# A change to a kernel

A Trainium2 kernel in raw Bass. Each change is traced through the code before it is run; then its result is given, and at the end why.

## The inputs

From the reference program:

~~~python
kernel_name = 'mk_sandwich_d2_jaxref_r4_773f9b'
~~~

The reference program's inputs, by name, type and shape:

~~~text
L0_attn_hidden_states: float32 [4, 512, 512]
L0_attn_in_proj_w: float32 [1024, 512]
L0_attn_gate_proj_w: float32 [1024, 512]
L0_attn_out_proj_w: float32 [512, 1024]
L0_attn_conv_weight: float32 [1024, 4]
L0_attn_conv_bias: float32 [1024]
L0_attn_dt_w: float32 [16, 64]
L0_attn_dt_b: float32 [16]
L0_attn_A_log: float32 [16, 64]
L0_attn_B: float32 [16, 64]
L0_attn_C: float32 [16, 64]
L0_attn_D: float32 [16, 64]
L0_ffn_gate_weight: float32 [8, 512]
L0_ffn_gate_up_weights: float32 [8, 704, 512]
L0_ffn_down_weights: float32 [8, 512, 352]
L0_ffn_shared_gate_up: float32 [1408, 512]
L0_ffn_shared_down: float32 [512, 704]
L1_attn_Wq: float32 [512, 2048]
L1_attn_Wk: float32 [512, 2048]
L1_attn_Wv: float32 [512, 2048]
L1_attn_Wa: float32 [512, 16]
L1_attn_ba: float32 [16]
L1_attn_Wb: float32 [512, 16]
L1_attn_bb: float32 [16]
L1_attn_Wg: float32 [512, 2048]
L1_attn_Wo: float32 [2048, 512]
L1_attn_qcw: float32 [2048, 4]
L1_attn_qcb: float32 [2048]
L1_attn_kcw: float32 [2048, 4]
L1_attn_kcb: float32 [2048]
L1_attn_vcw: float32 [2048, 4]
L1_attn_vcb: float32 [2048]
L1_attn_ln_w: float32 [128]
L1_attn_ln_b: float32 [128]
L1_ffn_switch_w: float32 [8, 262144]
L1_ffn_switch_b: float32 [8]
L1_ffn_w1: float32 [8, 32, 32]
L1_ffn_b1: float32 [8, 32]
L1_ffn_w2: float32 [8, 32, 32]
L1_ffn_b2: float32 [8, 32]
L1_ffn_w3: float32 [512, 512]
L1_ffn_b3: float32 [512]
~~~

## The kernel

This version passes the check below. Parts that the changes do not touch are left out, as marked.

~~~python
from contextlib import ExitStack
import concourse.bass as bass
from concourse import mybir
from concourse.alu_op_type import AluOpType as ALU
ACT = mybir.ActivationFunctionType
AX = mybir.AxisListType
F32 = mybir.dt.float32
U32 = mybir.dt.uint32
I32 = mybir.dt.int32
P = 128
DM = 512
KD = DM // P
NB = 4
SEQ = 512
TPB = SEQ // P
# ... lines 16 to 18 left out
CT = INNER // P
TAPS = 4
NE = 8
FE = 352
FT = [(0, 128), (128, 128), (256, 96)]
NSH = 2
NX = NE + NSH
# ... lines 26 to 36 left out
GATED = len(FT) - 1
UNGATED = [f for f in range(NSH * len(FT)) if f != GATED]
KEPT = [NB - 2, NB - 1]
AHEAD = 5
class Program:
    def __init__(self, nc, io):
        self.nc, self.io = nc, io
        self.lasting = ExitStack()
# ... lines 45 to 49 left out
    def swdge_sem(self, name):
        return self.lasting.enter_context(self.nc.semaphore(name))
# ... lines 52 to 59 left out
    def sb(self, stack, name, shape, dt=F32):
        return stack.enter_context(self.nc.sbuf_tensor(name, shape, dt))
    def ps(self, stack, name, shape, dt=F32):
        return stack.enter_context(self.nc.psum_tensor(name, shape, dt))
def stand(e, passed):
    e.sem_inc(passed, 1)
# ... lines 66 to 74 left out
def rstd_vector(e, ve, t, g, var, step, n):
# ... lines 76 to 80 left out
    for i in range(3):
        e.wait_ge(step, n + 4 * i + 3)
        e.tensor_tensor(t, g, g, ALU.mult).then_inc(step, 1)
        e.wait_ge(step, n + 4 * i + 4)
        e.tensor_tensor(t, t, ve, ALU.mult).then_inc(step, 1)
        e.wait_ge(step, n + 4 * i + 5)
# ... lines 87 to 93 stand in the diff
    T1 = TAPS - 1
    RS = 15
    with ExitStack() as st:
        sb = lambda n, s: pr.sb(st, "a_" + n, s)
        ps = lambda n, s: pr.ps(st, "a_ps_" + n, s)
# ... lines 99 to 113 left out
        drive = sb("drive", [P, 2, SEQ])
        skip = sb("skip", [P, 2, SEQ])
        state = sb("state", [P, 2, SEQ])
        y = sb("y", [P, TPB, DM])
# ... lines 118 to 126 stand in the diff
        first_loaded, second_loaded, out_loaded = sem("first_weights_loaded"), sem("second_weights_loaded"), sem("out_weights_loaded")
        cols_loaded, shared_loaded = sem("columns_loaded"), sem("shared_loaded")
        head_mask, dt_made, exp_made, neg_made = sem("head_mask"), sem("dt_made"), sem("exp_made"), sem("neg_made")
        pj_ready, gt_ready, dt_ready, yo_ready = sem("pj_ready"), sem("gt_ready"), sem("dt_ready"), sem("yo_ready")
        tap_done = sem("tap_done")
        conv_step = sem("conv_step")
        gt_free = sem("gt_free")
        silu_done = sem("silu_done")
        soft_step = sem("soft_step")
        pos_done = sem("pos_done")
# ... lines 137 to 152 left out
        def _(e):
# ... lines 154 to 163 left out
            e.dma_start(s_gu0[:, :, 0:2 * FE], io["w_gu"][NE]).then_inc(shared_loaded, 16)
            e.dma_start(s_gu0[:, :, 2 * FE:2 * FE + NE], io["gate_w"]).then_inc(shared_loaded, 16)
# ... lines 166 to 176 left out
            e.wait_ge(shared_loaded, 16 * 2)
        @block.gpsimd
        def _(e):
# ... lines 180 to 196 left out
            for m in range(NB * CT):
                c = m % CT
                e.wait_ge(silu_done, m + 1)
# ... lines 200 to 203 left out
        def _(e):
            def turn_tile(i, c):
                j = i * TPB + c
                e.wait_ge(x_normed, j + 1)
                if j > 0:
                    e.wait_ge(xt_done, j)
                for k in range(KD):
                    mm = e.transpose(turned[:, k, :], yn[:, c, k * P:(k + 1) * P], con["ident"][:, :])
                mm.then_inc(turn_ready, 1)
            def turn(i):
                for c in range(TPB):
                    turn_tile(i, c)
            def project_in(m):
                b, c = m // CT, m % CT
                if m >= 2:
                    e.wait_ge(conv_step, (m - 1) * T1)
                for k in range(KD):
                    mm = e.matmul(pj[c % 2][:, :], w_in[:, k, c * P:(c + 1) * P], XT[:, b, k, :],
                                  start=(k == 0), stop=(k == KD - 1))
                mm.then_inc(pj_ready, 1)
            def project_gate(m):
# ... lines 225 to 227 left out
                for k in range(KD):
                    mm = e.matmul(gt[:, :], w_gate[:, k, c * P:(c + 1) * P], XT[:, b, k, :],
                                  start=(k == 0), stop=(k == KD - 1))
                mm.then_inc(gt_ready, 1)
            def step_size(m):
                c = m % CT
                e.wait_ge(silu_done, m + 1)
                if m >= 2:
                    e.wait_ge(pos_done, m - 1)
                e.matmul(dtp[c % 2][:, :], dt_mat[:, c, :], xc[:, c, :], start=True, stop=True).then_inc(dt_ready, 1)
            def out(b, t, lo, hi):
                if lo == 0 and b * TPB + t >= 2:
                    e.wait_ge(y_free, b * TPB + t - 1)
                for c in range(lo, hi):
# ... lines 242 to 248 left out
            turn(0)
# ... lines 250 to 254 left out
            for h in range(NH2):
# ... lines 256 to 262 left out
                if h in (1, 2):
                    project_in(m)
                    step_size(m - 1)
                    turn_tile(h, 1)
                    project_gate(m)
                    turn_tile(h, 2)
                    project_in(m + 1)
                    turn_tile(h, 3)
# ... lines 271 to 281 left out
                if b < 0:
                    turn_tile(h + 1, 0)
                    step_size(m + 2)
                else:
                    between = (lambda c: turn_tile(turned_in[h], c)) if h in turned_in else (lambda c: None)
# ... lines 287 to 289 left out
                    out(b, t, CT // 2, CT)
                    between(1)
                    step_size(m + 3)
                    out(b, t + 1, 0, CT // 2)
# ... lines 294 to 302 stand in the diff
            out(NB - 1, 3, 0, CT // 2)
# ... lines 304 to 310 stand in the diff
                            (dt_w, "dt_w"), (col_b, "col_b"), (col_c, "col_c"), (col_d, "col_d")):
                e.dma_start(t[:], io[name]).then_inc(cols_loaded, 16)
            def turn_tile(i, c):
                e.wait_ge(turn_ready, i * TPB + c + 1)
                e.activation(XT[:, i % NB, :, c * P:(c + 1) * P], turned[:, :, :], ACT.Copy).then_inc(xt_done, 1)
            def turn(i):
                for c in range(TPB):
                    turn_tile(i, c)
            def first(m):
                b, c = m // CT, m % CT
                e.wait_ge(pj_ready, m + 1)
                if m >= 2:
                    e.wait_ge(silu_done, m - 1)
                e.activation(conv[:, c % 2, :], pj[c % 2][:, :], ACT.Identity, bias=conv_b[:, c:c + 1],
# ... lines 325 to 329 left out
            def silu(m):
                c = m % CT
                e.wait_ge(conv_step, (m + 1) * T1)
# ... lines 333 to 335 left out
                e.activation(xc[:, c, :], conv[:, c % 2, :], ACT.Silu).then_inc(silu_done, 1)
            def step_size(m):
                c = m % CT
                z, s = dtp[c % 2][:, :], soft[:, c % 2, :]
# ... lines 340 to 343 left out
                e.activation(pos[:, c % 2, :], z, ACT.Relu, bias=dt_b[:, c:c + 1]).then_inc(pos_done, 1)
# ... lines 345 to 354 left out
            def take_y(b, t):
# ... lines 356 to 358 left out
                e.activation(y[:, t, :], yo[t % 2][:, :], ACT.Copy, scale=0.5).then_inc(y_free, 1)
            e.wait_ge(cols_loaded, 16 * 8)
            e.activation(exp_a[:, :], a_log[:, :], ACT.Exp).then_inc(exp_made, 1)
            turn(0)
            turned_in = {0: 1, 1: 2, 2: 3, 5: NB, 7: NB + 1}
            for h in range(NH2):
# ... lines 365 to 375 left out
                between = (lambda c: turn_tile(turned_in[h], c)) if h in turned_in else (lambda c: None)
# ... lines 377 to 424 left out
        def _(e):
# ... lines 426 to 469 left out
            def taps(m):
                c = m % CT
                e.wait_ge(tap_done, m + 1)
                for s in range(1, TAPS):
                    if s > 1:
                        e.wait_ge(conv_step, m * T1 + s - 1)
                    o = conv[:, c % 2, s:SEQ]
                    e.scalar_tensor_tensor(o, pj[c % 2][:, 0:SEQ - s], conv_w[:, c, TAPS - 1 - s:TAPS - s], o,
                                           ALU.mult, ALU.add).then_inc(conv_step, 1)
            def size(m):
                i = m % 2
                e.wait_ge(soft_step, 3 * m + 3)
                e.wait_ge(pos_done, m + 1)
# ... lines 483 to 485 left out
            def driven(m):
                c, i = m % CT, m % 2
                e.wait_ge(dt_done, m + 1)
                e.wait_ge(silu_done, m + 1)
# ... lines 490 to 622 left out
class KeptShared:
    def __init__(self, XT, s_gu0):
        tiles = XT[:, :, :, :].rearrange("p b k s -> p (b k) s")
        self.w_dn = tiles[:, NB * KD - NSH * len(FT):, :].rearrange("p (i f) d -> p i f d", i=NSH)
        gated = s_gu0[:, :, :].rearrange("p k f -> p (k f)")[:, 0:len(KEPT) * SEQ]
        self.gated = gated.rearrange("p (b s) -> p b s", b=len(KEPT))
        self.acts = tiles
    def act(self, b, f):
        j = KEPT.index(b)
        if f == GATED:
            return self.gated[:, j, :]
        return self.acts[:, j * len(UNGATED) + UNGATED.index(f), :]
class ExpertRows:
    def __init__(self, pr, stack):
# ... lines 637 to 643 stand in the diff
        sb = lambda n, s, dt=F32: pr.sb(st, "b_" + n, s, dt)
        ps = lambda n, s: pr.ps(st, "b_ps_" + n, s)
        sem = lambda n: pr.sem("b_" + n)
        shape = [P, NT, NE]
        t = route_tiles(sb, NT)
        s_gu1, s_dn = sb("s_gu1", [P, KD, 2 * FE]), sb("s_dn", [P, NSH, len(FT), DM])
        hs = [sb(f"hs{i}", [P, SEQ]) for i in range(2)]
        act = sb("act", [P, NF + NB - 1, SEQ])
        gate_rows = sb("gate_rows", [NE, NB, SEQ])
# ... lines 653 to 659 left out
        tile_i, tile_f = sb("tile_i", [P, 2, NT], I32), sb("tile_f", [P, 2, NT])
        at = sb("at", [P, 2, NT], U32)
        tile_no, passed, expert_f = sb("tile_no", [P, NS]), sb("passed", [P, NS, NE - 1]), sb("expert_f", [P, NS])
# ... lines 663 to 671 stand in the diff
        rows_copied = sem("rows_copied")
        GW = FT[GATED][1]
        others = UNGATED
        tiles_of = [(b, GATED) for b in range(NB)] + [(b, f) for b in range(NB) for f in others]
        of_batch = lambda b, lo=0, hi=NF - 1: range(NB + (NF - 1) * b + lo, NB + (NF - 1) * b + hi)
        slot = lambda b, f: NF + b - 1 if f == GATED and b > 0 else f
        prefer_made, routing_made = sem("prefer_made"), sem("routing_made")
        logits_ready, counts_ready = sem("logits_ready"), sem("counts_ready")
        route = sem("route")
# ... lines 681 to 686 left out
        g_ready, u_ready = sem("g_ready"), sem("u_ready")
        silu_done = sem("silu_done")
        act_done = sem("act_done")
        y_ready = sem("y_ready")
        y_copied = sem("y_copied")
        y_stored = [sem("y_stored0"), sem("y_stored1")]
# ... lines 693 to 695 left out
        def _(e):
            e.dma_start(s_gu1[:, :, :], io["w_gu"][NE + 1]).then_inc(s_gu_loaded, 16)
# ... lines 698 to 701 left out
            for x in range(NE):
                e.dma_start(w_gu[:, x], io["w_gu"][x]).then_inc(gu_loaded, 16)
            for b in range(NB - len(KEPT)):
                for c in range(TPB):
                    e.wait_ge(y_copied, b * TPB + c + TPB + 1)
                    e.dma_start(rows(io["y_shared"], b)[:, c, :], y[c % 2][:, :]).then_inc(y_stored[c % 2], 16)
            for s in y_stored:
                e.wait_ge(s, 16 * (NT - TPB * len(KEPT)) // 2 + 16)
            e.wait_ge(token_loaded, 16)
        @block.gpsimd
        def _(e):
            for s, k in ((route, 1), (act_done, 2), (y_ready, TPB), (y_copied, TPB), (y_stored[0], 16), (y_stored[1], 16)):
                e.sem_inc(s, k)
            e.memset(no_token[:, :], 0).then_inc(routing_made, 1)
            for x in range(NE):
                e.memset(t["prefer"][:, x:x + 1], float(NE - x)).then_inc(prefer_made, 1)
            e.memset(first_of_expert[:, :, :], 1.0).then_inc(prefer_made, 1)
            e.wait_ge(prefer_made, NE + 1)
# ... lines 720 to 735 left out
            e.dma_start(rt.token[:, :], io["slot_token"].rearrange("(p t) o -> p (t o)", p=P)).then_inc(token_loaded, 16)
            pr.clear_retired(e)
            e.wait_ge(token_loaded, 16)
            for i in range(2):
                e.tensor_copy(rows_in.one_token[i][:, :], rt.token[:, i:i + 1]).then_inc(first_copied, 1)
            for i in range(2):
                e.wait_ge(first_copied, i + 1)
                e.indirect_dma_start(rows_in.x[i][:, :], None, io["xn"].rearrange("b s d -> (b s) d"),
                                     bass.IndirectOffsetOnAxis(rows_in.one_token[i][:, :], 0)).then_inc(rows_in.loaded[i], 16)
        @block.tensor
        def _(e):
            def gate_logits(b):
                e.wait_ge(rows_copied, b + 1)
                for c in range(TPB):
                    mm = e.transpose(logits[:, b * TPB + c, :], gate_rows[:, b, c * P:(c + 1) * P], con["ident"][0:NE, 0:NE])
                if b == NB - 1:
                    mm.then_inc(logits_ready, 1)
            def counts():
                e.wait_ge(chosen, 1)
                for dst, mask in ((earlier, "before"), (in_tile, "ones")):
                    mm = e.matmul(dst, con[mask][:, :], t["key"][:, :, :], start=True, stop=True)
                mm.then_inc(counts_ready, 1)
            def up(s):
# ... lines 759 to 771 stand in the diff
                i, width = f // len(FT), FT[f % len(FT)][1]
                return e.matmul(y_ps[c][:, :], act[0:width, slot(b, f), c * P:(c + 1) * P], s_dn[0:width, i, f % len(FT), :],
                                start=(f == GATED), stop=(f == NF - 1))
            def downs(b):
                acts_before = 2 + of_batch(b)[-1]
                e.wait_ge(act_done, acts_before)
                for c in range(TPB):
                    e.wait_ge(y_copied, TPB * b + c + 1)
                    for f in [GATED] + others[:-1]:
                        down(b, c, f)
# ... lines 782 to 791 stand in the diff
            counts()
            for s in of_batch(0, 4):
                up(s)
            e.wait_ge(s_dn_loaded, 16 * NSH)
# ... lines 796 to 802 left out
        @block.scalar
        def _(e):
            def silus(of):
                for s in of:
# ... lines 807 to 816 stand in the diff
                    e.wait_ge(y_stored[c % 2], 16 * (TPB // 2 * b + c // 2) + 16)
                    e.activation(y[c % 2][:, :], y_ps[c][:, :], ACT.Copy).then_inc(y_copied, 1)
            e.preload_act_table_set("silu_and_others")
            silus(range(NB + 2))
# ... lines 821 to 831 left out
        def _(e):
            def acts(of):
                for s in of:
                    b, f = tiles_of[s]
                    width = FT[f % len(FT)][1]
                    if f == 0 and b > 0 and b not in KEPT:
                        e.wait_ge(y_ready, TPB * b + TPB)
# ... lines 839 to 845 stand in the diff
            m = softmax_front(e, logits, t, shape, route, 1)
            m = softmax_back(e, t, shape, route, m + 1)
            m = top2(e, t["score"][:, :, :], shape, t, route, m)
            e.wait_ge(route, m)
            e.tensor_tensor(t["key"][:, :, :], t["one1"][:, :, :], t["one2"][:, :, :], ALU.add).then_inc(chosen, 1)
            def of_choice(dst, table, m):
                for k, one in enumerate(("one1", "one2")):
# ... lines 853 to 855 left out
                    e.tensor_reduce(dst[:, k, :], t["rest"][:, :, :], AX.X, ALU.add).then_inc(route, 1)
                    m += 2
                return m
            m = of_choice(rt.weight, t["score"][:, :, :], m)
# ... lines 860 to 885 left out
            e.tensor_copy(rt.slot[:, :, :], slot_f[:, :, :]).then_inc(route, 1)
            e.tensor_scalar(at_f[:, :, :], slot_f[:, :, :], float(NS), None, ALU.mult).then_inc(route, 1)
            e.wait_ge(route, m + 2)
            e.tensor_scalar(tile_i[:, :, :], rt.slot[:, :, :].bitcast(I32), P.bit_length() - 1, None, ALU.arith_shift_right).then_inc(route, 1)
# ... lines 890 to 902 left out
            e.tensor_copy(rt.expert[:, :], expert_f[0:1, :]).then_inc(route, 1)
            for b in range(1, NB):
                if b == NB - 1:
                    acts(of_batch(b, 0, NF - 2))
                    for k in KEPT:
                        e.tensor_copy(kept.act(k, GATED)[0:GW, :], act[0:GW, slot(k, GATED), :]).then_inc(gated_kept, 1)
# ... lines 909 to 911 left out
def phase_moe_experts(pr, con, w_gu, gu_loaded, rt, rows_in, kept):
    nc, io = pr.nc, pr.io
    NF = len(FT)
    with ExitStack() as st:
        sb = lambda n, s, dt=F32: pr.sb(st, "x_" + n, s, dt)
        ps = lambda n, s: pr.ps(st, "x_ps_" + n, s)
# ... lines 918 to 922 left out
        hs, act, actT = two(sb, "hs", [P, FE]), two(sb, "act", [P, FE]), two(sb, "actT", [P, NF, P])
        y = two(sb, "y", [P, DM])
        g_ps, u_ps = two(ps, "g", [P, SEQ]), two(ps, "u", [P, SEQ])
        xt_ps, at_ps = ps("xt", [P, KD, P]), ps("at", [P, KD, P])
        y_ps = two(ps, "y", [P, DM])
# ... lines 928 to 932 left out
        silu_done = sem("silu_done")
        act_done = sem("act_done")
        at_ready, at_done = sem("at_ready"), sem("at_done")
        y_ready = sem("y_ready")
        y_copied = sem("y_copied")
        y_stored = [sem("y_stored0"), sem("y_stored1")]
# ... lines 939 to 948 left out
        def _(e):
            for i in range(NE):
                e.dma_start(w_dn[:, i], io["w_dn"][i]).then_inc(dn_loaded, 16)
            def store(t, par, half):
                e.wait_ge(y_copied, t + 3)
                stand(e, pr.waits_passed)
                e.dma_start(io["y_slots"][t], y[par][:, :]).then_inc(y_stored[par], 16)
            for i in range(NSH):
                e.dma_start(kept.w_dn[:, i], io["w_dn"][NE + i]).then_inc(kept_loaded, 16)
# ... lines 958 to 962 left out
        def _(e):
            for s, k in ((xt_ready, 2), (act_done, 2), (y_copied, 2), (y_stored[0], 16), (y_stored[1], 16)):
                e.sem_inc(s, k)
            def gather(t, par, half):
                e.wait_ge(xt_ready, t + 1)
                stand(e, pr.waits_passed)
                e.tensor_copy(one_token[par][:, :], rt.token[:, bass.ds(t, 1)]).then_inc(copied, 1)
# ... lines 970 to 977 left out
        def _(e):
# ... lines 979 to 983 left out
            def down(t, par):
# ... lines 985 to 987 left out
                e.wait_ge(y_copied, t + 1)
# ... lines 989 to 991 left out
                mm.then_inc(y_ready, 1)
            def tile(t, par, half):
                expert = e.value_load(rt.expert[0:1, bass.ds(t, 1)], min_val=0, max_val=NE - 1)
                e.wait_ge(xt_done, t + 1)
                e.wait_ge(act_done, t + 1)
# ... lines 997 to 1004 left out
                e.wait_ge(act_done, t + 3)
# ... lines 1006 to 1008 left out
            e.wait_ge(gu_loaded, 16 * NE)
# ... lines 1010 to 1013 left out
        def _(e):
            e.preload_act_table_set("silu_and_others")
            def copy_xT(t, par):
                e.wait_ge(xt_ready, t + 3)
                e.activation(xT[par][:, :, :], xt_ps[:, :, :], ACT.Copy).then_inc(xt_done, 1)
            def copy_y(t, par, half):
                e.wait_ge(y_ready, t + 1)
                e.wait_ge(y_stored[par], 16 * half + 16)
                e.activation(y[par][:, :], y_ps[par][:, :], ACT.Copy).then_inc(y_copied, 1)
            def tile(t, par, half):
                e.wait_ge(gu_ready, t + 1)
                e.activation(hs[par][:, :], g_ps[par][:, 0:FE], ACT.Silu).then_inc(silu_done, 1)
# ... lines 1026 to 1033 left out
        def _(e):
            def tile(t, par, half):
                e.wait_ge(gu_ready, t + 1)
                e.wait_ge(silu_done, t + 1)
                e.tensor_tensor(act[par][:, :], hs[par][:, :], u_ps[par][:, 0:FE], ALU.mult).then_inc(act_done, 1)
                e.wait_ge(at_ready, t + 1)
                for f0, n, width in ((0, NF - 1, P), (NF - 1, 1, FT[-1][1])):
                    e.tensor_copy(actT[par][0:width, f0:f0 + n, :], at_ps[0:width, f0:f0 + n, :]).then_inc(at_done, 1)
# ... lines 1042 to 1060 left out
def phase_moe_out(pr, con, XT, rt, tab, first, kept):
    nc, io = pr.nc, pr.io
    T1 = TAPS - 1
    UNITS = 3 * HG
    PJ = 3
    STAGES = 4
    with ExitStack() as st:
# ... lines 1068 to 1089 left out
        pj = [pr.ps(st, f"o_ps_pj{i}", [P, SEQ]) for i in range(PJ)]
        shared_loaded, x_loaded = [sem(f"shared_loaded{i}") for i in range(2)], [sem(f"x_loaded{i}") for i in range(2)]
# ... lines 1092 to 1102 left out
        middle_made, cum_copied, rows_ready, rows_copied, rows_stored = sem("middle_made"), sem("cum_copied"), sem("rows_ready"), sem("rows_copied"), sem("rows_stored")
        pj_ready, tap_done, conv_step, silu_done = sem("pj_ready"), sem("tap_done"), sem("conv_step"), sem("silu_done")
# ... lines 1105 to 1113 left out
        def _(e):
            def load(b):
                e.dma_start(shared[b % 2][:, :, :], rows(io["y_shared"], b)).then_inc(shared_loaded[b % 2], 16)
# ... lines 1117 to 1125 left out
            for b in range(NB):
# ... lines 1127 to 1129 left out
                e.dma_start(io["xt_d"][b], XT[:, b, :, :]).then_inc(xt_stored, 16)
# ... lines 1131 to 1151 left out
            e.wait_ge(rows_copied, 1)
# ... lines 1153 to 1160 left out
        def _(e):
            for b in range(NB):
                if b >= 2:
                    e.wait_ge(y_done, TPB * (b - 1))
                for c in range(TPB):
                    for k in range(2):
                        n = b * TPB + c
                        e.indirect_dma_start(picked[b % 2][k][:, c, :], None, io["y_slots"].rearrange("t p d -> (t p) d"),
                                             bass.IndirectOffsetOnAxis(rt.slot[:, k, n:n + 1], 0)).then_inc(picked_loaded[b % 2][c], 16)
# ... lines 1170 to 1180 left out
        def _(e):
            def down(i):
# ... lines 1183 to 1186 left out
                for f in order:
                    width = FT[f % len(FT)][1]
# ... lines 1189 to 1191 left out
            def turn(b):
                for c in range(TPB):
                    j = b * TPB + c
                    e.wait_ge(x_normed, j + 1)
                    if j >= 2:
                        e.wait_ge(xt_done, j - 1)
                    for k in range(KD):
                        mm = e.transpose(turned[c % 2][:, k, :], xn[:, c, k * P:(k + 1) * P], con["ident"][:, :])
                    mm.then_inc(turn_ready, 1)
            def gate_logits(b):
                e.wait_ge(ab_loaded, 32)
                e.wait_ge(xt_done, TPB * (b + 1))
                if b == 1:
                    e.wait_ge(z0_done, 1)
                for c in range(TPB):
                    for k in range(KD):
                        mm = e.matmul(z_ps[:, b * TPB + c, :], XT[:, b, k, c * P:(c + 1) * P], w_ab[:, k, :],
                                      start=(k == 0), stop=(k == KD - 1))
                mm.then_inc(z_ready, 1)
            def unit(u):
# ... lines 1212 to 1216 left out
                if u >= PJ:
                    e.wait_ge(conv_step, T1 * (u - PJ + 1))
# ... lines 1219 to 1259 left out
        def _(e):
            def scale(b, src, dst, mv_ready, mv, ln, rs, nb, ln_done, rstd, offset, normed):
# ... lines 1262 to 1267 left out
                for c in range(TPB):
                    e.activation(dst[:, c, :], src[:, c, :], ACT.Identity, bias=nb[:, c:c + 1], scale=rs[:, c:c + 1]).then_inc(normed, 1)
# ... lines 1270 to 1277 left out
            def take_turned(b):
                for c in range(TPB):
                    e.wait_ge(turn_ready, b * TPB + c + 1)
                    e.activation(XT[:, b, :, c * P:(c + 1) * P], turned[c % 2][:, :, :], ACT.Copy).then_inc(xt_done, 1)
# ... lines 1282 to 1288 left out
            def silu(u):
                e.wait_ge(conv_step, T1 * (u + 1))
                e.activation(dest(u), dest(u), ACT.Silu).then_inc(silu_done, 1)
            def take_down(i):
# ... lines 1293 to 1296 left out
                e.activation(first.conv[:, i % STAGES, :], pj[i % PJ][:, :], ACT.Copy).then_inc(down_copied, 1)
# ... lines 1298 to 1315 left out
            for b in range(1, NB):
# ... lines 1317 to 1326 left out
                if b == 2:
                    e.wait_ge(cum0_ready, 1)
                    e.activation(cum0, cum_ps[0][:, 0:TPB * HG], ACT.Copy).then_inc(cum0_copied, 1)
# ... lines 1330 to 1332 left out
                if b == 2:
                    e.wait_ge(row0_ready, 1)
                    e.activation(row0, cum_ps[2][0:TPB * HG, 0:P], ACT.Copy).then_inc(row0_copied, 1)
# ... lines 1336 to 1345 left out
            e.activation(cum.rearrange("p i m -> p (i m)"), cum_ps[0], ACT.Copy).then_inc(cum_copied, 1)
# ... lines 1347 to 1350 left out
            e.activation(cum_rows[:, :, :], turned[0][:, 0:2, :], ACT.Copy).then_inc(rows_copied, 1)
        @block.vector
        def _(e):
# ... lines 1354 to 1363 left out
            def sums(b):
                i = b % 2
                weight = lambda k, c: rt.weight[:, k, b * TPB + c:b * TPB + c + 1]
                e.wait_ge(shared_loaded[i], 16 * (b // 2 + 1))
# ... lines 1368 to 1382 left out
            def taps(u):
                m, h = u // HG, u % HG
                e.wait_ge(tap_done, u + 1)
                for s in range(1, TAPS):
                    if s > 1:
                        e.wait_ge(conv_step, T1 * u + s - 1)
                    o = dest(u)[:, s:SEQ]
                    e.scalar_tensor_tensor(o, pj[u % PJ][:, 0:SEQ - s], first.conv_t[0][:, m, h, TAPS - 1 - s:TAPS - s], o,
                                           ALU.mult, ALU.add).then_inc(conv_step, 1)
# ... lines 1392 to 1433 left out
            taps(UNITS - 1)
            e.wait_ge(logs_done, 2 * NG)
            e.wait_ge(cum_copied, 1)
# ... lines 1437 to 1448 stand in the diff
           ("gain", "decay_before", "decay_upto", "decay_all")}
    tab["not_yet"] = pr.sb(stack, "c_not_yet", [P, P])
    tab["G"] = pr.sb(stack, "c_G", [P, TPB, HG, P])
    tab["xs1"] = pr.sb(stack, "c_xs1", [P, KD, SEQ])
    return tab
def phase_delta(pr, con, XT, tab, given):
# ... lines 1455 to 1468 left out
    with ExitStack() as st:
        sb = lambda n, s: pr.sb(st, "c_" + n, s)
        ps = lambda n, s: pr.ps(st, "c_ps_" + n, s)
        sem = lambda n: pr.sem("c_" + n)
        w, conv_t = given.w, given.conv_t
        in_XT = [XT[:, b, :, :].rearrange("p c (h m) -> p c h m", h=HG) for b in range(NB)]
        ln_w, ln_b = sb("ln_w", [P, DH]), sb("ln_b", [P, DH])
        xs = [given.xs0, tab["xs1"]]
        heads = [given.heads, {m: sb(f"{m}T1", [P, HG, SEQ]) for m in "kq"}]
# ... lines 1478 to 1480 left out
        gain, before, upto, whole = ([tab[k][:, r // NB, r % NB] for r in range(NR)] for k in ("gain", "decay_before", "decay_upto", "decay_all"))
# ... lines 1482 to 1484 left out
        R, T = sb("R", [P, TPB, HG, P]), sb("T", [P, TPB, HG, P])
# ... lines 1486 to 1500 left out
        pj = [ps(f"pj{i}", [P, SEQ]) for i in range(2)]
        kk_ps, kq_ps, d_ps, z_ps, r_ps, t_ps = (ps(k, [P, SEQ]) for k in ("kk", "kq", "d", "z", "r", "t"))
        by_head = lambda bank: bank[:, :].rearrange("p (h m) -> p h m", h=HG)
        kk, kq, d4, z4, r4, t4 = (by_head(x) for x in (kk_ps, kq_ps, d_ps, z_ps, r_ps, t_ps))
        gate_bank = lambda xb, i: z_ps if i == 1 else pj[(xb + i) % 2]
# ... lines 1506 to 1512 left out
        bank_of = [[pj[(s + u + (u > HG + 1)) % 2] for u in range(CONVS)] for s in range(2)]
# ... lines 1514 to 1528 left out
        conv_step = sem("conv_step")
        silu_done, v_first_done = sem("silu_done"), sem("v_first_done")
# ... lines 1531 to 1564 left out
        def _(e):
# ... lines 1566 to 1569 left out
            def w_here(m, hg):
                e.wait_ge(w_loaded[m], 16 * hg + 16)
                e.sem_inc(w_ready[m], NB)
# ... lines 1573 to 1577 left out
            e.sem_inc(cum_loaded, 16)
            for i in range(2):
                e.sem_inc(xs_loaded[i], 16)
                e.sem_inc(ct_loaded[i], 16)
            for m in "kqvg":
                e.sem_inc(w_loaded[m], 16)
            for m in "kqvg":
                w_here(m, 0)
            for r in range(NR):
# ... lines 1587 to 1596 left out
                if r + 2 < NR:
                    e.wait_ge(gp_ready, TPB * r + TPB)
                    e.wait_ge(conv_step, TAP_STEPS * (CONVS * (r + 1) + 2))
# ... lines 1600 to 1634 left out
        def _(e):
            for s, k in ((conv_step, (CONVS + 2) * TAP_STEPS), (silu_done, CONVS + 4), (ot_done, 2), (ot_stored, 16),
                         (pj_ready, CONVS), (tap_done, CONVS), (cum_masked, TPB), (G_biased, TPB)):
                e.sem_inc(s, k)
# ... lines 1639 to 1693 left out
        def _(e):
            def unit(q, xb, u, halves_=(0, 1), xs_at=None, ks=None):
                for half in halves_:
                    if half == 0:
# ... lines 1698 to 1709 left out
                        elif u == HG + 3:
                            e.wait_ge(conv_step, TAP_STEPS * (CONVS * q + u))
                        else:
                            e.wait_ge(conv_step, TAP_STEPS * (CONVS * q + u + 1))
# ... lines 1714 to 1717 left out
            def gate_piece(r, xb, i, last):
                if i == 0:
# ... lines 1720 to 1722 left out
                    e.wait_ge(conv_step, TAP_STEPS * (CONVS * (r + 1) + (2 if last else 4)))
# ... lines 1724 to 1728 left out
                else:
                    e.wait_ge(g_copied, TPB * r + i - 1)
                    if i == TPB - 1 and not last:
                        e.wait_ge(conv_step, TAP_STEPS * (CONVS * (r + 1) + 5))
# ... lines 1733 to 1735 left out
            def out_part(n, of):
                for h in of:
                    if h == 0:
                        e.wait_ge(ahead_loaded[n], 16)
                        if n == 0:
                            e.wait_ge(conv_step, TAP_STEPS * (CONVS * (NR - 1) + CONVS + 1))
# ... lines 1742 to 1758 left out
            def a_round(r, buf, half, last=False):
# ... lines 1760 to 1769 left out
                e.wait_ge(silu_done, CONVS * r + 2 * HG + 4)
# ... lines 1771 to 1796 left out
                e.wait_ge(silu_done, CONVS * r + CONVS + 4)
# ... lines 1798 to 1821 left out
                def r_blocks():
# ... lines 1823 to 1826 left out
                    if not last:
                        e.wait_ge(conv_step, TAP_STEPS * (CONVS * (r + 1) + HG + 2))
# ... lines 1829 to 1886 left out
                for c in range(TPB):
# ... lines 1888 to 1912 left out
                    if c == 0 and not last:
                        e.wait_ge(conv_step, TAP_STEPS * (CONVS * (r + 1) + 2 * HG))
# ... lines 1915 to 1939 left out
        def _(e):
# ... lines 1941 to 1943 left out
            def tap(q, buf, u, ct_at):
# ... lines 1945 to 1948 left out
                e.wait_ge(silu_done, CONVS * q + u + 1)
                e.activation(conv[:, u % 4, :], bank_of[buf][u][:, :], ACT.Identity, bias=conv_t[buf][:, m, h, TAPS:TAPS + 1],
                             scale=conv_t[buf][:, m, h, TAPS - 1:TAPS]).then_inc(tap_done, 1)
            def silu(q, buf, u):
                e.wait_ge(conv_step, TAP_STEPS * (CONVS * q + u + 3))
                e.activation(heads[buf]["kqv"[u // HG]][:, u % HG, :], conv[:, u % 4, :], ACT.Silu).then_inc(silu_done, 1)
            def store(n, dst):
                e.wait_ge(ot_ready, n + 1)
                e.wait_ge(ot_stored, 16 * n + 16)
                e.activation(oT[:, :, :], d4, ACT.Copy).then_inc(ot_done, 1)
                e.wait_ge(ot_done, n + 3)
                e.dma_start(dst, oT[:, :, :]).then_inc(ot_stored, 16)
# ... lines 1961 to 1973 left out
            def keep(n):
                e.wait_ge(ahead_ready, n + 1)
                e.activation(given.kept_out(n), ahead_bank[n][:, :], ACT.Copy).then_inc(ahead_kept, 1)
            ot_round = io["ot_d"].rearrange("g b c p h m -> (g b) c p h m")
            def a_round(r, buf, half, last=False):
# ... lines 1979 to 1991 left out
                for c in range(TPB):
# ... lines 1993 to 1998 left out
                    for q in range(TPB):
                        on_q = slice(32 * q, 32 * q + 32)
                        e.activation(corners[on_q, c, :, :], negL[on_q, c, :, on_q], ACT.Copy).then_inc(corner_cut, 1)
# ... lines 2002 to 2238 left out
def phase_out(pr, con, XT, given):
# ... lines 2240 to 2242 left out
    with ExitStack() as st:
        sb = lambda n, s: pr.sb(st, "d_" + n, s)
        ps = lambda n, s: pr.ps(st, "d_ps_" + n, s)
# ... lines 2246 to 2296 left out
        logits_ready, route, exp_done = sem("logits_ready"), sem("route"), sem("exp_done")
        diag_done = sem("diag_done")
        h_ready, gelu_done, o_ready, mixed_done = sem("h_ready"), sem("gelu_done"), sem("o_ready"), sem("mixed_done")
        z_ready, z_added, z_stats, z_means, z_step, z_normed, out_done = (sem("z_" + k) for k in ("ready", "added", "stats", "means", "step", "normed", "out_done"))
# ... lines 2301 to 2305 left out
        def _(e):
# ... lines 2307 to 2333 left out
            for dst, name in ((w1, "w1"), (w2, "w2"), (b1, "b1"), (b2, "b2")):
                e.dma_start(dst[:], io[name]).then_inc(loaded, 16)
# ... lines 2336 to 2373 left out
        def _(e):
# ... lines 2375 to 2385 left out
            def turn(n):
                e.wait_ge(x_normed, n + 1)
                if n >= 1:
                    e.wait_ge(xt_done, n)
                for k in range(KD):
                    mm = e.transpose(turned[:, k, :], xn[n % 2][:, k * P:(k + 1) * P], con["ident"][:, :])
                mm.then_inc(turn_ready, 1)
# ... lines 2393 to 2442 left out
            e.sem_inc(yo_ready, AHEAD)
# ... lines 2444 to 2489 left out
        def _(e):
            def take_turned(n):
                e.wait_ge(turn_ready, n + 1)
                e.activation(XT[:, n // TPB, :, n % TPB * P:(n % TPB + 1) * P], turned[:, :, :], ACT.Copy).then_inc(xt_done, 1)
            def scale(n, dst, src, means, mv, ln_done, ln, rstd, rs, offset, nb, normed):
# ... lines 2495 to 2500 left out
                e.activation(dst, src, ACT.Identity, bias=nb[:, 0:1], scale=rs[:, 0:1]).then_inc(normed, 1)
# ... lines 2502 to 2564 left out
        def _(e):
# ... lines 2566 to 2621 left out
            def choose(b):
                m = ROUTE_STEPS * b + ROUTE_BACK
                def pick(dst, table, of, step):
# ... lines 2625 to 2628 left out
                    e.tensor_reduce(dst, chosen[i][:, :, :], AX.X, ALU.add).then_inc(route, 1)
                    return step + 2
                def pick_bias(dst, table, of, step):
# ... lines 2632 to 2634 left out
                    e.tensor_reduce(dst, chosen[0][:, 0, :], AX.X, ALU.add).then_inc(route, 1)
                    return step + 2
                def by_block(dst, first, second, step):
                    e.wait_ge(route, step)
                    e.tensor_scalar(dst, t[first][:, 0, :], odd_block[:, 0:1], None, ALU.mult).then_inc(route, 1)
                    e.wait_ge(route, step + 1)
                    e.scalar_tensor_tensor(dst, t[second][:, 0, :], odd_block[:, 1:2], dst, ALU.mult, ALU.add).then_inc(route, 1)
# ... lines 2642 to 2771 left out
def program(nc, io):
# ... lines 2773 to 2780 left out
    pr = Program(nc, io)
    with pr.lasting as lasting:
        con = constants(pr, lasting)
        XT = pr.sb(lasting, "XT", [P, NB, KD, SEQ])
        with ExitStack() as first:
            rt = Routing(pr, first)
# ... lines 2787 to 2795 stand in the diff
                tab = gate_tables(pr, tables)
                phase_moe_out(pr, con, XT, rt, tab, given, kept)
                pr.retire_sems()
                phase_delta(pr, con, XT, tab, given)
            pr.retire_sems()
            phase_out(pr, con, XT, given)
def host_layout(d):
    import numpy as np
    col = lambda a: np.ascontiguousarray(np.asarray(a).reshape(CT, P).T)
# ... lines 2805 to 2812 left out
    o["conv_b"] = col(g["L0_attn_conv_bias"])
    o["dt_w"] = col(g["L0_attn_dt_w"])
    o["dt_b"] = col(np.repeat(g["L0_attn_dt_b"], 64))
    o["a_log"] = col(g["L0_attn_A_log"])
    o["col_b"], o["col_c"], o["col_d"] = col(g["L0_attn_B"]), col(g["L0_attn_C"]), col(g["L0_attn_D"])
    sgu, sdn = g["L0_ffn_shared_gate_up"], g["L0_ffn_shared_down"]
    fs = NSH * FE
    gu = np.concatenate([g["L0_ffn_gate_up_weights"]] + [
        np.concatenate([sgu[i * FE:(i + 1) * FE], sgu[fs + i * FE:fs + (i + 1) * FE]])[None] for i in range(NSH)])
    o["w_gu"] = np.ascontiguousarray(gu.transpose(0, 2, 1).reshape(NX, KD, P, 2 * FE).transpose(0, 2, 1, 3))
    dn = np.concatenate([g["L0_ffn_down_weights"]] + [sdn[None, :, i * FE:(i + 1) * FE] for i in range(NSH)])
    rows_in = np.zeros((NX, len(FT) * P, DM), dn.dtype)
    rows_in[:, :FE] = dn.transpose(0, 2, 1)
    o["w_dn"] = np.ascontiguousarray(rows_in.reshape(NX, len(FT), P, DM).transpose(0, 2, 1, 3))
# ... lines 2827 to 2857 left out
~~~

## The check

Each version is built for the chip and then run in the instruction-level simulator with its race detector on. The run must end, and the outputs must be finite and agree with the reference within bounds. A version can fail by a data race, a semaphore race, a deadlock, NaN or inf, wrong values, a read of memory that it has not written, or a refusal by the build. The simulator fills memory that was never written with NaN and refuses most reads of bytes that still belong to an earlier tile.

## Change 1, to the kernel above

~~~diff
--- before.py
+++ after.py
@@ -87,7 +87,7 @@
         e.tensor_scalar(t, t, -0.5, 1.5, ALU.mult, ALU.add).then_inc(step, 1)
         e.wait_ge(step, n + 4 * i + 6)
         e.tensor_tensor(g, g, t, ALU.mult).then_inc(step, 1)
-def phase_ssm(pr, con, XT, s_gu0):
+def phase_ssm(pr, con, XT, s_gu0, early):
     nc, io = pr.nc, pr.io
     NH2 = 2 * NB
     HT = CT // 2
@@ -118,9 +118,8 @@
         x, yn = sb("x", [P, TPB, DM]), sb("yn", [P, TPB, DM])
         st_, mv = sb("st", [P, TPB, 6]), sb("mv", [P, TPB, 2])
         ve, rt, rs = sb("ve", [P, TPB]), sb("rt", [P, TPB]), sb("rs", [P, TPB])
-        pj = [ps(f"pj{i}", [P, SEQ]) for i in range(2)]
+        pj, dtp = early[0:2], early[2:4]
         gt = ps("gt", [P, SEQ])
-        dtp = [ps(f"dtp{i}", [P, SEQ]) for i in range(2)]
         yo = [ps(f"yo{i}", [P, DM]) for i in range(2)]
         turned = ps("tp", [P, KD, P])
         made = sem("constants_made")
@@ -294,9 +293,16 @@
                     between(2)
                     out(b, t + 1, CT // 2, CT)
                     between(3)
+            def shared_up(b, dst, col, n):
+                for k in range(KD):
+                    e.matmul(dst[0:n, :], s_gu0[:, k, col:col + n], XT[:, b, k, :], start=(k == 0), stop=(k == KD - 1))
+            lo, width = FT[GATED]
             out(NB - 1, 0, 0, CT)
             out(NB - 1, 1, 0, CT)
             out(NB - 1, 2, 0, CT // 2)
+            e.wait_ge(shared_loaded, 16 * 2)
+            e.wait_ge(conv_step, NB * CT * T1)
+            shared_up(0, pj[0], lo, width)
             turn_tile(NB + 2, 0)
             out(NB - 1, 2, CT // 2, CT)
             turn_tile(NB + 2, 1)
@@ -304,7 +310,14 @@
             turn_tile(NB + 2, 2)
             out(NB - 1, 3, CT // 2, CT)
             turn_tile(NB + 2, 3)
-            turn(NB + 3)
+            e.wait_ge(pos_done, NB * CT)
+            shared_up(0, dtp[0], FE + lo, width + NE)
+            turn_tile(NB + 3, 0)
+            shared_up(1, pj[1], lo, width)
+            turn_tile(NB + 3, 1)
+            shared_up(1, dtp[1], FE + lo, width + NE)
+            turn_tile(NB + 3, 2)
+            turn_tile(NB + 3, 3)
         @block.scalar
         def _(e):
             for t, name in ((conv_w, "conv_w"), (conv_b, "conv_b"), (dt_b, "dt_b"), (a_log, "a_log"),
@@ -637,7 +650,7 @@
         self.x = [pr.sb(stack, f"x_x{i}", [P, DM]) for i in range(2)]
         self.one_token = [pr.sb(stack, f"x_one_token{i}", [P, 1], U32) for i in range(2)]
         self.loaded = [pr.swdge_sem(f"x_x_loaded{i}") for i in range(2)]
-def phase_moe_shared(pr, con, XT, w_gu, gu_loaded, rt, s_gu0, rows_in, kept):
+def phase_moe_shared(pr, con, XT, w_gu, gu_loaded, rt, s_gu0, rows_in, kept, early):
     nc, io = pr.nc, pr.io
     NF = NSH * len(FT)
     with ExitStack() as st:
@@ -663,9 +676,9 @@
         token_id = sb("token_id", [P, NT], I32)
         no_token = sb("no_token", [P, NS], U32)
         one_at, one_id = [sb(f"one_at{k}", [P, 1], U32) for k in range(2)], sb("one_id", [P, 1], I32)
-        g_ps = [ps(f"g{i}", [P, SEQ]) for i in range(2)]
-        u_ps = [ps(f"u{i}", [P, SEQ]) for i in range(2)]
         y_ps = [ps(f"y{i}", [P, DM]) for i in range(TPB)]
+        g_of = lambda s: y_ps[3] if s == 2 else early[s % 2]
+        u_of = lambda s: y_ps[1] if s == 2 else early[2 + s % 2]
         as_tiles = lambda bank: bank[:, 0:NT * NE].rearrange("p (t e) -> p t e", e=NE)
         logits, earlier, in_tile = as_tiles(y_ps[0]), as_tiles(y_ps[1]), as_tiles(y_ps[2])
         s_gu_loaded, s_dn_loaded = sem("s_gu_loaded"), sem("s_dn_loaded")
@@ -759,13 +772,14 @@
                 b, f = tiles_of[s]
                 lo, width = FT[f % len(FT)]
                 s_gu = s_gu0 if f < len(FT) else s_gu1
-                e.wait_ge(act_done, s + 1)
-                if 2 <= s < NB + 2:
+                if s > 2:
+                    e.wait_ge(act_done, s + 1)
+                if 2 < s < NB + 2:
                     e.wait_ge(rows_copied, s - 1)
-                for dst, col, ready in ((g_ps, lo, g_ready), (u_ps, FE + lo, u_ready)):
-                    n = width + NE if f == GATED and dst is u_ps else width
+                for dst, col, ready in ((g_of(s), lo, g_ready), (u_of(s), FE + lo, u_ready)):
+                    n = width + NE if f == GATED and ready is u_ready else width
                     for k in range(KD):
-                        mm = e.matmul(dst[s % 2][0:n, :], s_gu[:, k, col:col + n], XT[:, b, k, :],
+                        mm = e.matmul(dst[0:n, :], s_gu[:, k, col:col + n], XT[:, b, k, :],
                                       start=(k == 0), stop=(k == KD - 1))
                     mm.then_inc(ready, 1)
             def down(b, c, f):
@@ -782,10 +796,11 @@
                 e.wait_ge(act_done, acts_before + 1)
                 for c in range(TPB):
                     down(b, c, NF - 1).then_inc(y_ready, 1)
-            for s in range(NB + 2):
+            e.sem_inc(g_ready, 2)
+            e.sem_inc(u_ready, 2)
+            for s in range(2, NB + 2):
                 up(s)
-                if s >= 2:
-                    gate_logits(s - 2)
+                gate_logits(s - 2)
             e.wait_ge(s_gu_loaded, 16)
             for s in of_batch(0, 2, 4):
                 up(s)
@@ -807,10 +822,12 @@
                     f = tiles_of[s][1]
                     width = FT[f % len(FT)][1]
                     e.wait_ge(g_ready, s + 1)
-                    e.activation(hs[s % 2][0:width, :], g_ps[s % 2][0:width, :], ACT.Silu).then_inc(silu_done, 1)
+                    if s == 2:
+                        e.wait_ge(act_done, s + 1)
+                    e.activation(hs[s % 2][0:width, :], g_of(s)[0:width, :], ACT.Silu).then_inc(silu_done, 1)
                     if f == GATED:
                         e.wait_ge(u_ready, s + 1)
-                        e.activation(gate_rows[:, s, :], u_ps[s % 2][GW:GW + NE, :], ACT.Copy).then_inc(rows_copied, 1)
+                        e.activation(gate_rows[:, s, :], u_of(s)[GW:GW + NE, :], ACT.Copy).then_inc(rows_copied, 1)
             def copies(b):
                 for c in range(TPB):
                     e.wait_ge(y_ready, TPB * b + c + TPB + 1)
@@ -839,7 +856,7 @@
                     e.wait_ge(u_ready, s + 1)
                     e.wait_ge(silu_done, s + 1)
                     dst = kept.act(b, f) if b in KEPT and f != GATED else act[:, slot(b, f), :]
-                    e.tensor_tensor(dst[0:width, :], hs[s % 2][0:width, :], u_ps[s % 2][0:width, :], ALU.mult).then_inc(act_done, 1)
+                    e.tensor_tensor(dst[0:width, :], hs[s % 2][0:width, :], u_of(s)[0:width, :], ALU.mult).then_inc(act_done, 1)
             acts(range(NB + 2))
             e.wait_ge(prefer_made, NE + 2)
             e.wait_ge(logits_ready, 1)
@@ -1437,12 +1454,13 @@
             e.wait_ge(G0_biased, TPB)
             flat = lambda a: a[:, :, :, :, :].rearrange("p g b c h -> p (g b c h)")
             e.tensor_tensor(flat(tab["gain"]), flat(log_beta), cum.rearrange("p i m -> p (i m)"), ALU.subtract).then_inc(tables_done, 1)
-def phase_moe(pr, con, XT, rt, s_gu0, kept):
+def phase_moe(pr, con, XT, rt, s_gu0, kept, early, banks):
     with ExitStack() as weights:
         w_gu = pr.sb(weights, "b_w_gu", [P, NE, KD, 2 * FE])
         gu_loaded = pr.sem("b_gu_loaded")
         rows_in = ExpertRows(pr, weights)
-        phase_moe_shared(pr, con, XT, w_gu, gu_loaded, rt, s_gu0, rows_in, kept)
+        phase_moe_shared(pr, con, XT, w_gu, gu_loaded, rt, s_gu0, rows_in, kept, early)
+        banks.close()
         phase_moe_experts(pr, con, w_gu, gu_loaded, rt, rows_in, kept)
 def gate_tables(pr, stack):
     tab = {k: pr.sb(stack, k + "_all", [P, NG, NB, TPB, HG]) for k in
@@ -2787,9 +2805,11 @@
             with ExitStack() as shared:
                 s_gu0 = pr.sb(shared, "s_gu0", [P, KD, 2 * FE + NE])
                 kept = KeptShared(XT, s_gu0)
-                phase_ssm(pr, con, XT, s_gu0)
+                banks = ExitStack()
+                early = [pr.ps(banks, f"early{i}", [P, SEQ]) for i in range(4)]
+                phase_ssm(pr, con, XT, s_gu0, early)
                 pr.retire_sems()
-                phase_moe(pr, con, XT, rt, s_gu0, kept)
+                phase_moe(pr, con, XT, rt, s_gu0, kept, early, banks)
             pr.retire_sems()
             given = DeltaInput(pr, first)
             with ExitStack() as tables:
~~~

### Trace

1. The diff, in order.
 - `phase_ssm` takes `early`. `pj, dtp = early[0:2], early[2:4]` replaces four local banks.
 - The SSM tensor tail gains `shared_up` into `pj[0]`, `dtp[0]`, `pj[1]`, `dtp[1]`, with waits on `shared_loaded`, `conv_step` and `pos_done`. `turn(NB + 3)` is unrolled.
 - `phase_moe_shared` drops `g_ps` and `u_ps`; `g_of` and `u_of` give `early` banks, or `y_ps[3]` and `y_ps[1]` at s = 2.
 - `up` waits on `act_done` only for s > 2 and on `rows_copied` for 2 < s < 6. `up(0)` and `up(1)` become `sem_inc(g_ready, 2)` and `sem_inc(u_ready, 2)`.
 - Scalar gains an `act_done` wait at s = 2. Scalar and vector operands are renamed.
 - `phase_moe` closes `banks` before the experts; `program` opens it.

2. PSUM space. In the SSM: 4 early, `gt`, 2 `yo` and `turned` (4 x 128 fp32 = 2 KiB) make 8 banks. Shared MoE: 4 early and 4 `y_ps` make 8. Experts, after the close: `g` 2, `u` 2, `xt`, `at` and `y` 2 make 8. The Trainium skill gives eight 2 KiB banks per partition, so each phase fits exactly.

3. Are the early products the right ones? `GATED` is 2, so lo = 256 and width = 96. The gate half reads columns 256..351. The up half starts at 352 + 256 = 608 with n = 104, ending at 712 = 2*FE + NE, which includes the router columns. `tiles_of[0]` is (0, 2) and `tiles_of[1]` is (1, 2). `g_of(0)`, `u_of(0)` are `early[0]`, `early[2]`, that is `pj[0]`, `dtp[0]`; s = 1 gives `pj[1]`, `dtp[1]`. Destinations and columns agree.

4. Are the inputs written? Both loads of `s_gu0` feed `shared_loaded`, and tensor waits for 32, the full count. `XT[:, 0]` holds the new data once `xt_done` is 20. If the omitted tensor table matches scalar's `7: NB + 1`, `turn_tile(NB + 1, 3)` has already waited for `xt_done` 23 before the first `shared_up`. `shared_up(1, ...)` needs 24; `turn_tile(NB + 2, 0)` has j = 24 and waits for exactly that. Both reads are covered.

5. Are the banks free? `conv_step` receives T1 = 3 increments per unit, so NB*CT*T1 means that every tap has read `pj`; scalar's `first` read precedes its taps. `pos_done` at NB*CT means that the last Relu read of `dtp` has ended, and ScalarE is strict FIFO. All projections and step sizes are issued before the tail, so neither wait depends on a later tensor instruction. No cycle here.

6. Is the `shared_up` result complete when scalar reads it in the next phase? `sem_inc(g_ready, 2)` does not itself show matmul completion: the Trainium skill's PSUM page warns that sequencer increments can precede an in-flight matmul. However, the last transposes follow every `shared_up`, matmuls complete in program order, and scalar has waited for those transposes through `turn_ready`. Vector reads `u_of(0)` only after `silu_done` 1. The data is ordered independently of the sequencer increment.

7. Does s = 2 collide? It writes `y_ps[3]` and `y_ps[1]`, unused so far in this phase. `counts` writes `y_ps[1]` only after later `up` calls wait for `act_done` beyond 5 and `rows_copied` 4, so the s = 2 readers are done. `down` reaches `y_ps[3]` later still. s = 3 writes `early[1]`, `early[3]` after `act_done` 4 and `rows_copied` 2; s = 4 waits for 5 and 3; s = 5 for 6 and 4. `hs[0]` at s = 2 is guarded by scalar's new wait for `act_done` 3, meant to cover vector's first product. The bytes are safe if that count means what it says.

8. Does it? `act_done` has two incrementing engines: gpsimd's `(act_done, 2)` and vector's product with `.then_inc(act_done, 1)`. Before the change, `up(0)` waited for `act_done` 1. No vector product existed yet, so only gpsimd could satisfy that wait. Tensor then produced `g_ready` 1, scalar `silu_done` 1, and vector its first increment. The seed therefore preceded every vector increment.

9. After the change tensor executes `e.sem_inc(g_ready, 2)` and `e.sem_inc(u_ready, 2)` with no printed preceding wait on gpsimd. Scalar goes from `preload_act_table_set` into s = 0 and 1, waiting only on `g_ready` and `u_ready`. Vector's `acts(range(NB + 2))` waits on `u_ready` and `silu_done`. For s = 0 and 1, no link in this chain comes from gpsimd. The condition `if s > 2` removed the wait from precisely these links.

10. Counting both orders: gpsimd first gives 2, then vector 3, so scalar's wait for 3 is met by vector's s = 0 increment. Vector first gives 1, 2, and then gpsimd's 2 makes 4, so gpsimd's increment meets the same wait. Tensor's wait for 4 at s = 3 has the same ambiguity: vector's second increment meets it in one order, gpsimd's in the other.

11. Can a wrong byte follow? Vector can make at most two increments before scalar passes, since its third needs `silu_done` 3. Reaching 3 therefore always includes the seed and vector's s = 0, and reaching 4 includes s = 1. Data order survives; what is lost is the order of increments from two engines on one semaphore.

12. Do the other seeds keep their order? Tensor's `y_ready` increments follow its `y_copied` waits, first for 1, which gpsimd seeds after `y_ready`. Scalar's `y_copied` increments follow `y_ready` 5. Those chains stand, and only `act_done` lost its link. `g_ready` and `u_ready` are incremented by tensor alone, in queue order.

13. Weighing: space, operands, columns, XT readiness, bank reuse and `hs` reuse close, and no deadlock appears. The remaining fault is the unordered seed of `act_done`, on which waits for 3 and 4 can be met by different increments. It exists in the ordering on every schedule, although values remain right. The forecast is a semaphore-race report, with a pass possible if the detector accepts sums whose required members are always present.

Verdict before the run: it fails with a semaphore race (chance of passing: 39 in 100).

### Result

The version passed the check. It also gave the right result on a Trainium2 chip.

## Why change 1 passed

A near version failed with a semaphore race:

~~~text
SemaphoreRace: Activation (I-3610) waits for semaphore $168 b_g_ready >= 1, which can be met by PE (I-3323) (incremented it to 1) and also by Pool (I-3196) (incremented it to 3): on hardware the wait may pass after either.
~~~

From that version to this one:

~~~diff
--- before.py
+++ after.py
@@ -724,5 +724,5 @@
         @block.gpsimd
         def _(e):
-            for s, k in ((route, 1), (act_done, 2), (g_ready, 2), (u_ready, 2), (y_ready, TPB), (y_copied, TPB), (y_stored[0], 16), (y_stored[1], 16)):
+            for s, k in ((route, 1), (act_done, 2), (y_ready, TPB), (y_copied, TPB), (y_stored[0], 16), (y_stored[1], 16)):
                 e.sem_inc(s, k)
             e.memset(no_token[:, :], 0).then_inc(routing_made, 1)
@@ -797,8 +797,9 @@
                 for c in range(TPB):
                     down(b, c, NF - 1).then_inc(y_ready, 1)
+            e.sem_inc(g_ready, 2)
+            e.sem_inc(u_ready, 2)
             for s in range(2, NB + 2):
                 up(s)
-                if s >= 2:
-                    gate_logits(s - 2)
+                gate_logits(s - 2)
             e.wait_ge(s_gu_loaded, 16)
             for s in of_batch(0, 2, 4):
@@ -822,4 +823,6 @@
                     width = FT[f % len(FT)][1]
                     e.wait_ge(g_ready, s + 1)
+                    if s == 2:
+                        e.wait_ge(act_done, s + 1)
                     e.activation(hs[s % 2][0:width, :], g_of(s)[0:width, :], ACT.Silu).then_inc(silu_done, 1)
                     if f == GATED:
~~~

The easiest place to break is the replacement for `up(0)` and `up(1)`: `g_ready` and `u_ready` must count two products made in the earlier phase. The near version had Pool add the 2. PE's `up(2)`, with no `act_done` or `rows_copied` wait, could increment first: the message has PE bringing `g_ready` to 1 and Pool to 3, so Activation's wait for 1 had two possible makers. The PE increment is likely the last gate matmul of `up(2)`, since its up half increments `u_ready`. `e.sem_inc(g_ready, 2)` and `e.sem_inc(u_ready, 2)` now stand on the tensor queue before that loop, so one engine makes every increment. The early matmuls are covered separately: later transposes were already waited for through `turn_ready`, and the Trainium skill's TensorE page says matmuls complete in program order.

`act_done` still mixes Pool's 2 with vector's increments, but its counts stay definite. Vector's third product needs `silu_done` 3, and scalar's added `e.wait_ge(act_done, s + 1)` holds that until 3. Vector alone can supply 2 and Pool alone 2, so 3 always includes the seed and vector's first product. Tensor's wait for 4 likewise includes the seed and two products. This comes from the code; that the checker accepts it for this reason is likely, its handling of such sums not being printed. The same line guards `hs[0]`.

The trace in hindsight. Step 13 went wrong. It forecast a report because "waits for 3 and 4 can be met by different increments", although step 11 had just shown that "Reaching 3 therefore always includes the seed and vector's s = 0, and reaching 4 includes s = 1". Steps 9 and 10 were right that no printed link orders Pool's seed before vector's first two increments. Step 9 named the wrong line for it, though: the waits for s = 0 and 1 went because `up(0)` and `up(1)` are no longer called, while `if s > 2` drops the wait only at s = 2. What was assumed is that a changeable last increment is enough for a race. The printed code showed that neither engine's share reaches the threshold alone: Pool gives 2, vector at most 2 before scalar passes `e.wait_ge(act_done, s + 1)`, and the waits ask for 3 and 4. Every order therefore leaves the same required increments behind each wait, though vector's second may also have come before scalar's wait for 3 passes. The trace's suspected `act_done` fault is thus present as an unordered sum in the passing version, but is not a fault there. The trace did see, in step 12, that PE alone increments `g_ready`; it did not treat that as the deciding line.

To carry over. When a change removes a wait that ordered a semaphore's seed, check each remaining threshold: can one engine's increments reach it without the other's, or does every order contain the same required increments? Where a seed stands for skipped work, check that no other engine's increments can reach the first threshold before it.
